# A change to a kernel

A Trainium2 kernel in Tile for eight cores. Each change is traced through the code before it is run; then its result is given, and at the end why.

## The inputs

From the reference program:

~~~python
kernel_name = 'mk_adj_preln_d2_adj_r2_3afb1b'
~~~

The reference program's inputs, by name, type and shape, before any split over the cores:

~~~text
x: bfloat16 [32, 256, 128]
adj: bfloat16 [32, 256, 256]
L0_gnn_w_se: bfloat16 [3, 128]
L0_gnn_b_se: bfloat16 [3]
L0_gnn_conv1_w: bfloat16 [128, 128, 1]
L0_gnn_bn1_g: bfloat16 [128]
L0_gnn_bn1_b: bfloat16 [128]
L0_gnn_bn1_m: bfloat16 [128]
L0_gnn_bn1_v: bfloat16 [128]
L0_gnn_conv2_w: bfloat16 [128, 128, 17]
L0_gnn_bn2_g: bfloat16 [128]
L0_gnn_bn2_b: bfloat16 [128]
L0_gnn_bn2_m: bfloat16 [128]
L0_gnn_bn2_v: bfloat16 [128]
L0_gnn_w_msg: bfloat16 [128, 128]
L0_gnn_b_msg: bfloat16 [128]
L0_gnn_w_ih: bfloat16 [384, 256]
L0_gnn_b_ih: bfloat16 [384]
L0_gnn_w_hh: bfloat16 [384, 128]
L0_gnn_b_hh: bfloat16 [384]
L1_gnn_W_a: bfloat16 [128, 128]
L1_gnn_bias: bfloat16 [1, 128]
~~~

## The kernel

This version passes the check below.

~~~python
import concourse.bass as bass
import concourse.tile as tile
from concourse import mybir
F32 = mybir.dt.float32
BF = mybir.dt.bfloat16
ALU = mybir.AluOpType
ACTF = mybir.ActivationFunctionType
ROWS = ("core_a", "core_b", "hbm")
G = 4
NEG = -9000000000000000.0 * 2.5
def input_shard_spec():
    return {"x": (ROWS, None, None), "adj": (ROWS, None, None)}
def kernel(tc, ins, outs):
    nc = tc.nc
    out = outs[0]
    ins = {k: (v[:] if not isinstance(v, bass.AP) else v) for k, v in ins.items()}
    out = out[:] if not isinstance(out, bass.AP) else out
    V, S, P, T = nc.vector, nc.scalar, nc.gpsimd, nc.tensor
    from contextlib import ExitStack
    with ExitStack() as es:
        cst = es.enter_context(tc.sbuf_pool(name="cst", bufs=1))
        wk = es.enter_context(tc.sbuf_pool(name="wk", bufs=4))
        ps = es.enter_context(tc.psum_pool(name="ps", bufs=4))
        psg = es.enter_context(tc.psum_pool(name="psg", bufs=2))
        xs = cst.tile([128, G, 2, 128], BF, name="xs")
        xv = ins["x"].rearrange("g (p b) d -> p g b d", b=2)
        adj = cst.tile([128, G, 2, 256], BF, name="adj")
        av = ins["adj"].rearrange("g (p b) m -> p g b m", b=2)
        vecs = cst.tile([128, 128], BF, name="vecs")
        w2 = cst.tile([128, 128, 17], BF, name="w2")
        c1w = cst.tile([128, 128], BF, name="c1w")
        msgw = cst.tile([128, 128], BF, name="msgw")
        wih = cst.tile([128, 3, 256], BF, name="wih")
        whh = cst.tile([128, 3, 128], BF, name="whh")
        wa = cst.tile([128, 128], BF, name="wa")
        gbias = cst.tile([128, 512], BF, name="gbias")
        mbias = cst.tile([128, 4, 128], BF, name="mbias")
        biasb = cst.tile([128, 128], BF, name="biasb")
        ident = cst.tile([128, 128], BF, name="ident")
        half = cst.tile([128, 128], BF, name="half")
        ones = cst.tile([128, 128], BF, name="ones")
        nhalf = cst.tile([128, 8], F32, name="nhalf")
        c1p = cst.tile([128, G, 2, 136], BF, name="c1p")
        U = cst.tile([128, 8, 128], BF, name="U")
        W = cst.tile([128, 8, 128], BF, name="W")
        def L(n):
            return ins["L0_gnn_" + n]
        V.memset(vecs[:], 0.0)
        V.memset(ident[:], 1.0)
        V.memset(nhalf[:], -0.5)
        nc.sync.dma_start(out=xs[:, 0:2], in_=xv[:, 0:2])
        nc.scalar.dma_start(out=c1w[:], in_=L("conv1_w").rearrange("o i k -> o (i k)"))
        nc.sync.dma_start(out=xs[:, 2:4], in_=xv[:, 2:4])
        nc.scalar.dma_start(out=msgw[:], in_=L("w_msg"))
        nc.sync.dma_start(out=vecs[8:11, :], in_=L("w_se"))
        P.affine_select(out=ident[:], in_=ident[:], compare_op=ALU.is_equal, fill=0.0, base=0, pattern=[[-1, 128]], channel_multiplier=1)
        for i, n in enumerate(["bn1_g", "bn2_g", "bn1_v", "bn2_v", "bn1_m", "bn2_m", "bn1_b", "bn2_b"]):
            eng = P if i % 2 else (nc.sync if i % 4 else nc.scalar)
            eng.dma_start(out=vecs[i : i + 1, :], in_=L(n)[None, :])
        nc.scalar.dma_start(out=w2[:], in_=L("conv2_w"))
        nc.sync.dma_start(out=adj[:, 0:2], in_=av[:, 0:2])
        V.memset(mbias[:], 0.0)
        V.memset(gbias[:], 0.0)
        nc.sync.dma_start(out=mbias[0:1, 0, :], in_=L("b_msg")[None, :])
        nc.scalar.dma_start(out=wih[:], in_=L("w_ih").rearrange("(t p) i -> p t i", p=128))
        nc.sync.dma_start(out=whh[:], in_=L("w_hh").rearrange("(t p) i -> p t i", p=128))
        nc.sync.dma_start(out=adj[:, 2:4], in_=av[:, 2:4])
        nc.sync.dma_start(out=gbias[0:1, 0:384], in_=L("b_ih")[None, :])
        nc.sync.dma_start(out=gbias[1:2, 0:256], in_=L("b_hh")[None, 0:256])
        nc.sync.dma_start(out=gbias[1:2, 384:512], in_=L("b_hh")[None, 256:384])
        nc.sync.dma_start(out=wa[:], in_=ins["L1_gnn_W_a"])
        nc.sync.dma_start(out=biasb[:], in_=ins["L1_gnn_bias"].to_broadcast((128, 128)))
        V.memset(ones[:], 1.0)
        V.memset(U[:], 0.0)
        V.memset(W[:], 0.0)
        V.memset(U[:, :, 11:13], -1.0)
        V.memset(W[:, :, 9:11], -1.0)
        V.memset(c1p[:, :, :, 0:4], 0.0)
        V.memset(c1p[:, :, :, 132:136], 0.0)
        P.tensor_scalar(out=half[:], in0=ident[:], scalar1=0.5, scalar2=0.0, op0=ALU.mult, op1=ALU.add)
        vt = cst.tile([128, 8], F32, name="vt")
        wseT = cst.tile([128, 3], BF, name="wseT")
        sc = cst.tile([128, 2], F32, name="sc")
        tmp2 = cst.tile([128, 2], F32, name="tmp2")
        bb = cst.tile([128, 2], F32, name="bb")
        wT1 = cst.tile([128, 2, 128], BF, name="wT1")
        w2T = cst.tile([128, 17, 128], BF, name="w2T")
        gT = cst.tile([128, 3, 3, 128], BF, name="gT")
        def prep_small():
            wps = ps.tile([128, 3, 128], BF, tag="ps", name="wps")
            T.transpose(wps[:, 0, :], c1w[:], ident[:])
            T.transpose(wps[:, 1, :], msgw[:], ident[:])
            S.copy(out=wT1[:], in_=wps[:, 0:2, :])
            T.transpose(wps[:, 2, :], vecs[:], ident[:])
            V.tensor_copy(out=vt[:], in_=wps[:, 2, 0:8])
            V.tensor_copy(out=wseT[:], in_=wps[:, 2, 8:11])
            P.tensor_scalar(out=tmp2[:], in0=vt[:, 2:4], scalar1=1e-5, scalar2=None, op0=ALU.add)
            P.tensor_tensor(out=tmp2[:], in0=tmp2[:], in1=nhalf[:, 0:2], op=ALU.pow)
            P.tensor_tensor(out=sc[:], in0=vt[:, 0:2], in1=tmp2[:], op=ALU.mult)
            P.tensor_tensor(out=bb[:], in0=vt[:, 4:6], in1=sc[:], op=ALU.mult)
            P.tensor_tensor(out=bb[:], in0=vt[:, 6:8], in1=bb[:], op=ALU.subtract)
            V.tensor_copy(out=mbias[0:1, 1:4, :], in_=mbias[0:1, 0:1, :].to_broadcast((1, 3, 128)))
        def prep_w2():
            V.tensor_scalar(out=w2[:], in0=w2[:], scalar1=sc[:, 1:2], scalar2=None, op0=ALU.mult)
            for k0 in (0, 6, 12):
                n = min(6, 17 - k0)
                p2 = ps.tile([128, 6, 128], BF, tag="ps", name="p2")
                for k in range(n):
                    T.transpose(p2[:, k, :], w2[:, :, k0 + k], ident[:])
                V.tensor_copy(out=w2T[:, k0 : k0 + n, :], in_=p2[:, 0:n, :])
        def prep_gru():
            for s in range(3):
                p2 = ps.tile([128, 3, 128], BF, tag="ps", name="p2g")
                for t in range(3):
                    src = whh[:, t, :] if s == 2 else wih[:, t, s * 128 : (s + 1) * 128]
                    T.transpose(p2[:, t, :], src, ident[:])
                S.copy(out=gT[:, s], in_=p2[:])
        h0 = cst.tile([128, G, 2, 128], BF, name="h0")
        hT = cst.tile([128, G, 2, 128], BF, name="hT")
        xcT = cst.tile([128, G, 2, 128], BF, name="xcT")
        nmT = cst.tile([128, G, 2, 128], BF, name="nmT")
        msg = cst.tile([128, G, 2, 128], BF, name="msg")
        x1 = cst.tile([128, G, 2, 128], BF, name="x1")
        x1m = cst.tile([128, G, 2, 128], BF, name="x1m")
        h2 = cst.tile([128, G, 2, 129], BF, name="h2")
        h2b = cst.tile([128, G, 2, 129], BF, name="h2b")
        mb = cst.tile([128, G, 2, 2, 128], BF, name="mb")
        UT = cst.tile([128, 2, 8, 128], BF, name="UT")
        y = [cst.tile([128, 2, 256], BF, name=f"y{q}") for q in range(2)]
        V.memset(h2b[:, :, :, 128:129], 1.0)
        def layernorm(src, dst, key):
            st = wk.tile([128, 4, 6], F32, tag="st" + key, name="st")
            mv = wk.tile([128, 4, 2], F32, tag="mv" + key, name="mv")
            rs = wk.tile([128, 4, 1], F32, tag="rs" + key, name="rs")
            for i in range(4):
                V.bn_stats(out=st[:, i, :], in_=src(i))
            for i in range(4):
                V.bn_aggr(out=mv[:, i, :], in_=st[:, i, :])
            P.tensor_scalar(out=rs[:], in0=mv[:, :, 1:2], scalar1=1e-5, scalar2=None, op0=ALU.add)
            P.tensor_tensor(out=rs[:], in0=rs[:], in1=nhalf[:, 0:4].unsqueeze(2), op=ALU.pow)
            yield
            for i in range(4):
                V.tensor_scalar(out=dst(i), in0=src(i), scalar1=mv[:, i, 0:1], scalar2=rs[:, i, :], op0=ALU.subtract, op1=ALU.mult)
        def pair(q):
            g0 = 2 * q
            gs = slice(g0, g0 + 2)
            bs = slice(4 * q, 4 * q + 4)
            yield from layernorm(lambda i: xs[:, g0 + i // 2, i % 2, :], lambda i: h0[:, g0 + i // 2, i % 2, :], "a")
            V.tensor_scalar(out=h0[:, gs], in0=h0[:, gs], scalar1=0.0, scalar2=None, op0=ALU.max)
            yield
            hp = ps.tile([128, 2, 2, 128], BF, tag="ps", name="hp")
            for g in range(2):
                for b in range(2):
                    T.transpose(hp[:, g, b, :], h0[:, g0 + g, b, :], ident[:])
            V.tensor_copy(out=hT[:, gs], in_=hp[:])
            yield
            sp = ps.tile([128, 4, 3], F32, tag="ps", name="sp")
            for i in range(4):
                T.matmul(sp[:, i, :], lhsT=hT[:, g0 + i // 2, i % 2, :], rhs=wseT[:], start=True, stop=True)
            sf = wk.tile([128, 4, 3], F32, name="sf")
            V.tensor_copy(out=sf[:], in_=sp[:])
            cp = ps.tile([128, 2, 2, 128], F32, tag="ps", name="cp")
            T.matmul(cp[:], lhsT=wT1[:, 0, :], rhs=hT[:, gs], start=True, stop=True)
            S.activation(out=c1p[:, gs, :, 4:132], in_=cp[:], func=ACTF.Relu, bias=bb[:, 0:1], scale=sc[:, 0:1])
            uv = U[:, bs, 0:9].rearrange("p n (r j) -> p n r j", j=3)
            wv = W[:, bs, 0:9].rearrange("p n (r j) -> p n r j", j=3)
            for r in (0, 2):
                P.tensor_copy(out=uv[:, :, r, :], in_=sf[:])
            sq = wk.tile([128, 4, 3], F32, name="sq")
            sqs = wk.tile([128, 4, 1], F32, name="sqs")
            V.tensor_tensor(out=sq[:], in0=sf[:], in1=sf[:], op=ALU.mult)
            V.tensor_reduce(out=sqs[:], in_=sq[:], axis=mybir.AxisListType.X, op=ALU.add)
            P.tensor_tensor(out=uv[:, :, 1, :], in0=sf[:], in1=uv[:, :, 0, :], op=ALU.subtract)
            V.tensor_scalar(out=wv[:, :, 0:2, :], in0=uv[:, :, 0:1, :].to_broadcast((128, 4, 2, 3)), scalar1=2.0, scalar2=None, op0=ALU.mult)
            V.tensor_scalar(out=wv[:, :, 2, :], in0=uv[:, :, 1, :], scalar1=2.0, scalar2=None, op0=ALU.mult)
            V.tensor_copy(out=U[:, bs, 9:10], in_=sqs[:])
            V.tensor_tensor(out=U[:, bs, 10:11], in0=sqs[:], in1=U[:, bs, 9:10], op=ALU.subtract)
            V.tensor_copy(out=W[:, bs, 11:13], in_=U[:, bs, 9:11])
            yield
            mp = ps.tile([128, 2, 2, 128], F32, tag="ps", name="mp")
            T.matmul(mp[:], lhsT=ones[:], rhs=mbias[:], start=True, stop=True)
            for i in range(4):
                T.matmul(mp[:, i // 2, i % 2, :], lhsT=hT[:, g0 + i // 2, i % 2, :], rhs=wT1[:, 1, :], start=False, stop=True, skip_group_check=True)
            S.activation(out=msg[:, gs], in_=mp[:], func=ACTF.Relu)
            yield
            up = ps.tile([128, 2, 4, 128], BF, tag="ps", name="up")
            for i in range(4):
                T.transpose(up[:, 0, i, :], U[:, 4 * q + i, :], ident[:])
                T.transpose(up[:, 1, i, :], W[:, 4 * q + i, :], ident[:])
            V.tensor_copy(out=UT[:, :, bs, :], in_=up[:])
            yield
            sTs = []
            for g in (g0, g0 + 1):
                dp = ps.tile([128, 2, 256], F32, tag="ps", name="dp")
                for bm in range(2):
                    T.matmul(dp[:, bm, :], lhsT=UT[:, 0, 2 * g + bm, :], rhs=UT[:, 1, 2 * g : 2 * g + 2, :], start=True, stop=True)
                a0 = wk.tile([128, 2, 256], BF, name="a0")
                S.activation(out=a0[:], in_=dp[:], func=ACTF.Exp)
                ap = ps.tile([128, 2, 2, 128], BF, tag="ps", name="ap")
                avw = adj[:, g].rearrange("p b (m c) -> p b c m", c=2)
                for bm in range(2):
                    for b in range(2):
                        T.transpose(ap[:, bm, b, :], avw[:, b, bm, :], ident[:])
                sT = wk.tile([128, 2, 256], BF, name="sT")
                V.tensor_tensor(out=sT[:], in0=a0[:], in1=ap[:].rearrange("p c b m -> p c (b m)"), op=ALU.mult)
                sTs.append(sT)
                P.tensor_scalar(out=mb[:, g].rearrange("p b c m -> p b m c"), in0=adj[:, g].rearrange("p b (m c) -> p b m c", c=2), scalar1=0.0, scalar2=NEG, op0=ALU.is_le, op1=ALU.mult)
                yield
            np_ = ps.tile([128, 2, 256], F32, tag="ps", name="np_")
            for g in range(2):
                for bm in range(2):
                    T.matmul(np_[:, g, :], lhsT=msg[:, g0 + g, bm, :], rhs=sTs[g][:, bm, :], start=(bm == 0), stop=(bm == 1))
            S.copy(out=nmT[:, gs].rearrange("p g b n -> p g (b n)"), in_=np_[:])
            yield
            if q == 0:
                prep_w2()
            cp = ps.tile([128, 2, 2, 128], F32, tag="ps", name="cp2")
            for b in range(2):
                T.matmul(cp[:, :, b, :], lhsT=ident[:], rhs=hT[:, gs, b, :], start=True, stop=False)
                for k in range(17):
                    s = b + k - 8
                    T.matmul(cp[:, :, b, :], lhsT=w2T[:, k, :], rhs=c1p[:, gs, s % 2, 4 + s // 2 : 132 + s // 2], start=False, stop=(k == 16))
            S.activation(out=xcT[:, gs], in_=cp[:], func=ACTF.Relu, bias=bb[:, 1:2])
            yield
            if q == 0:
                prep_gru()
            st = []
            for g in (g0, g0 + 1):
                gp = psg.tile([128, 2, 512], F32, name="gp")
                for b in range(2):
                    o = gp[:, b, :]
                    T.matmul(o, lhsT=ones[:], rhs=gbias[:], start=True, stop=True)
                    T.matmul(o[:, 0:256], lhsT=hT[:, g, b, :], rhs=gT[:, 2, 0:2, :], start=False, stop=False, skip_group_check=True)
                    T.matmul(o[:, 384:512], lhsT=hT[:, g, b, :], rhs=gT[:, 2, 2, :], start=False, stop=True, skip_group_check=True)
                    T.matmul(o[:, 0:384], lhsT=nmT[:, g, b, :], rhs=gT[:, 1], start=False, stop=False, skip_group_check=True)
                    T.matmul(o[:, 0:384], lhsT=xcT[:, g, b, :], rhs=gT[:, 0], start=False, stop=True, skip_group_check=True)
                trz = wk.tile([128, 2, 256], BF, name="trz")
                S.activation(out=trz[:], in_=gp[:, :, 0:256], func=ACTF.Tanh, scale=0.5)
                qq = wk.tile([128, 2, 128], BF, name="qq")
                V.scalar_tensor_tensor(out=qq[:], in0=trz[:, :, 0:128], scalar=1.0, in1=gp[:, :, 384:512], op0=ALU.add, op1=ALU.mult)
                st.append((g, gp, trz, qq))
                yield
            for g, gp, trz, qq in st:
                for b in range(2):
                    T.matmul(gp[:, b, 256:384], lhsT=half[:], rhs=qq[:, b, :], start=False, stop=True, skip_group_check=True)
                nn = wk.tile([128, 2, 128], BF, name="nn")
                S.activation(out=nn[:], in_=gp[:, :, 256:384], func=ACTF.Tanh)
                z = wk.tile([128, 2, 128], BF, name="z")
                V.tensor_scalar(out=z[:], in0=trz[:, :, 128:256], scalar1=0.5, scalar2=0.5, op0=ALU.mult, op1=ALU.add)
                u = wk.tile([128, 2, 128], BF, name="u")
                V.tensor_tensor(out=u[:], in0=h0[:, g], in1=nn[:], op=ALU.subtract)
                xn = wk.tile([128, 2, 128], BF, name="xn")
                P.tensor_tensor(out=xn[:], in0=xs[:, g], in1=nn[:], op=ALU.add)
                V.tensor_tensor(out=u[:], in0=u[:], in1=z[:], op=ALU.mult)
                V.tensor_tensor(out=x1[:, g], in0=u[:], in1=xn[:], op=ALU.add)
            yield
            yield from layernorm(lambda i: x1[:, g0 + i // 2, i % 2, :], lambda i: h2[:, g0 + i // 2, i % 2, 0:128], "b")
            yield
            tp = ps.tile([128, 2, 2, 128], BF, tag="ps", name="tp")
            for i in range(4):
                T.transpose(tp[:, i // 2, i % 2, :], h2[:, g0 + i // 2, i % 2, 0:128], ident[:])
            h2T = wk.tile([128, 2, 256], BF, name="h2T")
            V.tensor_scalar(out=h2T[:], in0=tp[:].rearrange("p g b n -> p g (b n)"), scalar1=0.0, scalar2=None, op0=ALU.max)
            for g in (g0, g0 + 1):
                V.scalar_tensor_tensor(out=h2b[:, g, :, 0:128], in0=h2[:, g, :, 0:128], scalar=0.0, in1=biasb[:].unsqueeze(1).to_broadcast((128, 2, 128)), op0=ALU.max, op1=ALU.add)
            P.tensor_scalar(out=x1m[:, gs], in0=x1[:, gs], scalar1=1.0, scalar2=-1.0, op0=ALU.mult, op1=ALU.add)
            yield
            xpp = ps.tile([128, 2, 256], F32, tag="ps", name="xpp")
            T.matmul(xpp[:], lhsT=wa[:], rhs=h2T[:], start=True, stop=True)
            xpT = wk.tile([128, 2, 256], BF, name="xpT")
            S.copy(out=xpT[:], in_=xpp[:])
            xp = ps.tile([128, 2, 2, 128], F32, tag="ps", name="xp")
            for i in range(4):
                T.matmul(xp[:, i // 2, i % 2, :], lhsT=h2T[:, i // 2, (i % 2) * 128 : (i % 2) * 128 + 128], rhs=wa[:], start=True, stop=True)
            xpn = wk.tile([128, 2, 2, 128], BF, name="xpn")
            V.tensor_copy(out=xpn[:], in_=xp[:])
            yield
            ms = wk.tile([128, 4], F32, name="ms")
            rm = wk.tile([128, 4], F32, name="rm")
            for g in range(2):
                a1 = ps.tile([128, 2, 256], F32, tag="ps", name="a1")
                for b in range(2):
                    T.matmul(a1[:, b, :], lhsT=xpT[:, g, b * 128 : (b + 1) * 128], rhs=xpT[:, g, :], start=True, stop=True)
                junk = wk.tile([128, 256], BF, name="junk")
                for b in range(2):
                    S.activation(out=junk[:], in_=a1[:, b, :], func=ACTF.Square, accum_out=ms[:, 2 * g + b : 2 * g + b + 1])
            P.tensor_tensor(out=rm[:], in0=ms[:], in1=nhalf[:, 0:4], op=ALU.pow)
            yield
            xq = wk.tile([128, 2, 2, 128], BF, name="xq")
            for i in range(4):
                V.tensor_scalar(out=xq[:, i // 2, i % 2, :], in0=xpn[:, i // 2, i % 2, :], scalar1=rm[:, i : i + 1], scalar2=None, op0=ALU.mult)
            tq = ps.tile([128, 2, 2, 128], BF, tag="ps", name="tq")
            for i in range(4):
                T.transpose(tq[:, i // 2, i % 2, :], xq[:, i // 2, i % 2, :], ident[:])
            xqT = wk.tile([128, 2, 256], BF, name="xqT")
            V.tensor_copy(out=xqT[:], in_=tq[:].rearrange("p g b n -> p g (b n)"))
            yield
            ps_ = []
            for g in range(2):
                a2 = ps.tile([128, 2, 256], F32, tag="ps", name="a2")
                a3 = ps.tile([128, 2, 256], F32, tag="ps", name="a3")
                for b in range(2):
                    T.matmul(a2[:, b, :], lhsT=xqT[:, g, b * 128 : (b + 1) * 128], rhs=xqT[:, g, :], start=True, stop=True)
                for b in range(2):
                    T.matmul(a3[:, b, :], lhsT=ident[:], rhs=mb[:, g0 + g, b].rearrange("p c m -> p (c m)"), start=True, stop=False)
                    T.matmul(a3[:, b, :], lhsT=xqT[:, g, b * 128 : (b + 1) * 128], rhs=xqT[:, g, :], start=False, stop=True)
                e = wk.tile([128, 2, 256], F32, name="e")
                S.activation(out=e[:], in_=a2[:], func=ACTF.Abs, scale=1.5)
                t = wk.tile([128, 2, 256], F32, name="t")
                nmx = wk.tile([128, 2], F32, name="nmx")
                p_ = wk.tile([128, 2, 256], BF, name="p_")
                for b in range(2):
                    V.tensor_tensor_reduce(out=t[:, b, :], in0=e[:, b, :], in1=a3[:, b, :], scale=-0.4, scalar=3.0e38, op0=ALU.add, op1=ALU.min, accum_out=nmx[:, b : b + 1])
                for b in range(2):
                    S.activation(out=p_[:, b, :], in_=t[:, b, :], func=ACTF.Exp, bias=nmx[:, b : b + 1], scale=-1.0)
                ps_.append(p_)
                yield
            pTs = []
            for g in range(2):
                pt = ps.tile([128, 2, 2, 128], BF, tag="ps", name="pt")
                for b in range(2):
                    for c in range(2):
                        T.transpose(pt[:, c, b, :], ps_[g][:, b, c * 128 : (c + 1) * 128], ident[:])
                pT = wk.tile([128, 2, 2, 128], BF, name="pT")
                V.tensor_copy(out=pT[:], in_=pt[:])
                pTs.append(pT)
            yield
            for g in range(2):
                op = ps.tile([128, 2, 129], F32, tag="ps", name="op")
                for b in range(2):
                    for c in range(2):
                        T.matmul(op[:, b, :], lhsT=pTs[g][:, c, b, :], rhs=h2b[:, g0 + g, c, :], start=(c == 0), stop=(c == 1))
                rd = wk.tile([128, 2, 1], F32, name="rd")
                V.reciprocal(rd[:], op[:, :, 128:129])
                ex = wk.tile([128, 2, 128], BF, name="ex")
                rl = wk.tile([128, 2, 128], BF, name="rl")
                for b in range(2):
                    S.activation(out=ex[:, b, :], in_=op[:, b, 0:128], func=ACTF.Exp, scale=rd[:, b, :])
                    V.tensor_scalar(out=rl[:, b, :], in0=op[:, b, 0:128], scalar1=rd[:, b, :], scalar2=0.0, op0=ALU.mult, op1=ALU.max)
                V.tensor_tensor(out=rl[:], in0=rl[:], in1=x1m[:, g0 + g], op=ALU.add)
                V.scalar_tensor_tensor(out=y[q][:, g, :].rearrange("p (b d) -> p b d", b=2), in0=ex[:], scalar=1.0, in1=rl[:], op0=ALU.min, op1=ALU.add)
                yield
            send(q)
        every = [cst.tile([128, 8, 512], BF, name=f"every{q}") for q in range(2)]
        ov = out.rearrange("(r g) (p b) d -> p r g (b d)", r=8, b=2)
        def send(q):
            with tc.collective(replica_groups=[list(range(8))], shared_outs=[every[q][:]], sems=1) as cc:
                (recv,) = cc.sems
                inc = cc.remote_dma_broadcast_einops(every[q][:], y[q][:].rearrange("p g f -> p (g f)"), remote_sem=recv, repeat="R p f -> S p R f")
                cc.wait_inc(recv, inc, acquire=[every[q][:]])
            for r in range(0, 8, 4):
                for g in range(2):
                    nc.sync.dma_start(out=ov[:, r : r + 4, 2 * q + g], in_=every[q][:, r : r + 4, g * 256 : (g + 1) * 256])
        prep_small()
        import itertools
        A, B = pair(0), pair(1)
        SKEW = 4
        done = object()
        for _ in range(SKEW):
            next(A)
        alive = [True, True]
        while any(alive):
            for i, gen in enumerate((A, B)):
                if alive[i] and next(gen, done) is done:
                    alive[i] = False
~~~

## The check

Each version is built for the chip and then run in the instruction-level simulator with its race detector on. The run must end, and the outputs must be finite and agree with the reference within bounds. A version can fail by a data race, a semaphore race, a deadlock, NaN or inf, wrong values, a read of memory that it has not written, or a refusal by the build. The simulator fills memory that was never written with NaN and refuses most reads of bytes that still belong to an earlier tile. Tile gives a tile its slot at its first write; tiles of one tag take their slots in the order in which the code first writes them, while other ready work may be reordered; a deadlock over slots is found when the kernel is built.

## Change 1, to the kernel above

~~~diff
--- before.py
+++ after.py
@@ -20,8 +20,7 @@
     with ExitStack() as es:
         cst = es.enter_context(tc.sbuf_pool(name="cst", bufs=1))
         wk = es.enter_context(tc.sbuf_pool(name="wk", bufs=4))
-        ps = es.enter_context(tc.psum_pool(name="ps", bufs=4))
-        psg = es.enter_context(tc.psum_pool(name="psg", bufs=2))
+        ps = es.enter_context(tc.psum_pool(name="ps", bufs=8))
         xs = cst.tile([128, G, 2, 128], BF, name="xs")
         xv = ins["x"].rearrange("g (p b) d -> p g b d", b=2)
         adj = cst.tile([128, G, 2, 256], BF, name="adj")
@@ -33,16 +32,15 @@
         wih = cst.tile([128, 3, 256], BF, name="wih")
         whh = cst.tile([128, 3, 128], BF, name="whh")
         wa = cst.tile([128, 128], BF, name="wa")
-        gbias = cst.tile([128, 512], BF, name="gbias")
-        mbias = cst.tile([128, 4, 128], BF, name="mbias")
+        gbias = cst.tile([2, 512], BF, name="gbias")
+        mbias = cst.tile([1, 128], BF, name="mbias")
         biasb = cst.tile([128, 128], BF, name="biasb")
         ident = cst.tile([128, 128], BF, name="ident")
         half = cst.tile([128, 128], BF, name="half")
-        ones = cst.tile([128, 128], BF, name="ones")
+        ones = cst.tile([2, 128], BF, name="ones")
         nhalf = cst.tile([128, 8], F32, name="nhalf")
         c1p = cst.tile([128, G, 2, 136], BF, name="c1p")
-        U = cst.tile([128, 8, 128], BF, name="U")
-        W = cst.tile([128, 8, 128], BF, name="W")
+        UW = cst.tile([128, 2, 2, 80], BF, name="UW")
         def L(n):
             return ins["L0_gnn_" + n]
         V.memset(vecs[:], 0.0)
@@ -50,31 +48,27 @@
         V.memset(nhalf[:], -0.5)
         nc.sync.dma_start(out=xs[:, 0:2], in_=xv[:, 0:2])
         nc.scalar.dma_start(out=c1w[:], in_=L("conv1_w").rearrange("o i k -> o (i k)"))
-        nc.sync.dma_start(out=xs[:, 2:4], in_=xv[:, 2:4])
+        nc.sync.dma_start(out=vecs[8:11, :], in_=L("w_se"))
         nc.scalar.dma_start(out=msgw[:], in_=L("w_msg"))
-        nc.sync.dma_start(out=vecs[8:11, :], in_=L("w_se"))
         P.affine_select(out=ident[:], in_=ident[:], compare_op=ALU.is_equal, fill=0.0, base=0, pattern=[[-1, 128]], channel_multiplier=1)
         for i, n in enumerate(["bn1_g", "bn2_g", "bn1_v", "bn2_v", "bn1_m", "bn2_m", "bn1_b", "bn2_b"]):
             eng = P if i % 2 else (nc.sync if i % 4 else nc.scalar)
             eng.dma_start(out=vecs[i : i + 1, :], in_=L(n)[None, :])
         nc.scalar.dma_start(out=w2[:], in_=L("conv2_w"))
         nc.sync.dma_start(out=adj[:, 0:2], in_=av[:, 0:2])
-        V.memset(mbias[:], 0.0)
+        nc.sync.dma_start(out=xs[:, 2:4], in_=xv[:, 2:4])
         V.memset(gbias[:], 0.0)
-        nc.sync.dma_start(out=mbias[0:1, 0, :], in_=L("b_msg")[None, :])
+        nc.sync.dma_start(out=mbias[:], in_=L("b_msg")[None, :])
         nc.scalar.dma_start(out=wih[:], in_=L("w_ih").rearrange("(t p) i -> p t i", p=128))
         nc.sync.dma_start(out=whh[:], in_=L("w_hh").rearrange("(t p) i -> p t i", p=128))
-        nc.sync.dma_start(out=adj[:, 2:4], in_=av[:, 2:4])
         nc.sync.dma_start(out=gbias[0:1, 0:384], in_=L("b_ih")[None, :])
         nc.sync.dma_start(out=gbias[1:2, 0:256], in_=L("b_hh")[None, 0:256])
         nc.sync.dma_start(out=gbias[1:2, 384:512], in_=L("b_hh")[None, 256:384])
+        nc.sync.dma_start(out=adj[:, 2:4], in_=av[:, 2:4])
         nc.sync.dma_start(out=wa[:], in_=ins["L1_gnn_W_a"])
         nc.sync.dma_start(out=biasb[:], in_=ins["L1_gnn_bias"].to_broadcast((128, 128)))
         V.memset(ones[:], 1.0)
-        V.memset(U[:], 0.0)
-        V.memset(W[:], 0.0)
-        V.memset(U[:, :, 11:13], -1.0)
-        V.memset(W[:, :, 9:11], -1.0)
+        V.memset(UW[:], -1.0)
         V.memset(c1p[:, :, :, 0:4], 0.0)
         V.memset(c1p[:, :, :, 132:136], 0.0)
         P.tensor_scalar(out=half[:], in0=ident[:], scalar1=0.5, scalar2=0.0, op0=ALU.mult, op1=ALU.add)
@@ -91,15 +85,15 @@
             T.transpose(wps[:, 0, :], c1w[:], ident[:])
             T.transpose(wps[:, 1, :], msgw[:], ident[:])
             S.copy(out=wT1[:], in_=wps[:, 0:2, :])
-            T.transpose(wps[:, 2, :], vecs[:], ident[:])
-            V.tensor_copy(out=vt[:], in_=wps[:, 2, 0:8])
-            V.tensor_copy(out=wseT[:], in_=wps[:, 2, 8:11])
+            wp2 = ps.tile([128, 128], BF, tag="ps", name="wp2")
+            T.transpose(wp2[:], vecs[:], ident[:])
+            V.tensor_copy(out=vt[:], in_=wp2[:, 0:8])
+            V.tensor_copy(out=wseT[:], in_=wp2[:, 8:11])
             P.tensor_scalar(out=tmp2[:], in0=vt[:, 2:4], scalar1=1e-5, scalar2=None, op0=ALU.add)
             P.tensor_tensor(out=tmp2[:], in0=tmp2[:], in1=nhalf[:, 0:2], op=ALU.pow)
-            P.tensor_tensor(out=sc[:], in0=vt[:, 0:2], in1=tmp2[:], op=ALU.mult)
-            P.tensor_tensor(out=bb[:], in0=vt[:, 4:6], in1=sc[:], op=ALU.mult)
-            P.tensor_tensor(out=bb[:], in0=vt[:, 6:8], in1=bb[:], op=ALU.subtract)
-            V.tensor_copy(out=mbias[0:1, 1:4, :], in_=mbias[0:1, 0:1, :].to_broadcast((1, 3, 128)))
+            V.tensor_tensor(out=sc[:], in0=vt[:, 0:2], in1=tmp2[:], op=ALU.mult)
+            V.tensor_tensor(out=bb[:], in0=vt[:, 4:6], in1=sc[:], op=ALU.mult)
+            V.tensor_tensor(out=bb[:], in0=vt[:, 6:8], in1=bb[:], op=ALU.subtract)
         def prep_w2():
             V.tensor_scalar(out=w2[:], in0=w2[:], scalar1=sc[:, 1:2], scalar2=None, op0=ALU.mult)
             for k0 in (0, 6, 12):
@@ -107,9 +101,9 @@
                 p2 = ps.tile([128, 6, 128], BF, tag="ps", name="p2")
                 for k in range(n):
                     T.transpose(p2[:, k, :], w2[:, :, k0 + k], ident[:])
-                V.tensor_copy(out=w2T[:, k0 : k0 + n, :], in_=p2[:, 0:n, :])
+                S.copy(out=w2T[:, k0 : k0 + n, :], in_=p2[:, 0:n, :])
         def prep_gru():
-            for s in range(3):
+            for s in (2, 1, 0):
                 p2 = ps.tile([128, 3, 128], BF, tag="ps", name="p2g")
                 for t in range(3):
                     src = whh[:, t, :] if s == 2 else wih[:, t, s * 128 : (s + 1) * 128]
@@ -121,13 +115,11 @@
         nmT = cst.tile([128, G, 2, 128], BF, name="nmT")
         msg = cst.tile([128, G, 2, 128], BF, name="msg")
         x1 = cst.tile([128, G, 2, 128], BF, name="x1")
-        x1m = cst.tile([128, G, 2, 128], BF, name="x1m")
-        h2 = cst.tile([128, G, 2, 129], BF, name="h2")
-        h2b = cst.tile([128, G, 2, 129], BF, name="h2b")
-        mb = cst.tile([128, G, 2, 2, 128], BF, name="mb")
-        UT = cst.tile([128, 2, 8, 128], BF, name="UT")
+        h2 = cst.tile([128, G, 2, 128], BF, name="h2")
+        h2b = cst.tile([128, G, 2, 128], BF, name="h2b")
+        mb = cst.tile([128, G, 2, 256], BF, name="mb")
+        UT = cst.tile([64, 2, 2, 2, 128], BF, name="UT")
         y = [cst.tile([128, 2, 256], BF, name=f"y{q}") for q in range(2)]
-        V.memset(h2b[:, :, :, 128:129], 1.0)
         def layernorm(src, dst, key):
             st = wk.tile([128, 4, 6], F32, tag="st" + key, name="st")
             mv = wk.tile([128, 4, 2], F32, tag="mv" + key, name="mv")
@@ -144,67 +136,60 @@
         def pair(q):
             g0 = 2 * q
             gs = slice(g0, g0 + 2)
-            bs = slice(4 * q, 4 * q + 4)
             yield from layernorm(lambda i: xs[:, g0 + i // 2, i % 2, :], lambda i: h0[:, g0 + i // 2, i % 2, :], "a")
-            V.tensor_scalar(out=h0[:, gs], in0=h0[:, gs], scalar1=0.0, scalar2=None, op0=ALU.max)
             yield
             hp = ps.tile([128, 2, 2, 128], BF, tag="ps", name="hp")
             for g in range(2):
                 for b in range(2):
                     T.transpose(hp[:, g, b, :], h0[:, g0 + g, b, :], ident[:])
-            V.tensor_copy(out=hT[:, gs], in_=hp[:])
-            yield
-            sp = ps.tile([128, 4, 3], F32, tag="ps", name="sp")
-            for i in range(4):
-                T.matmul(sp[:, i, :], lhsT=hT[:, g0 + i // 2, i % 2, :], rhs=wseT[:], start=True, stop=True)
-            sf = wk.tile([128, 4, 3], F32, name="sf")
-            V.tensor_copy(out=sf[:], in_=sp[:])
+            V.tensor_scalar(out=hT[:, gs], in0=hp[:], scalar1=0.0, scalar2=None, op0=ALU.max)
+            P.tensor_scalar(out=h0[:, gs], in0=h0[:, gs], scalar1=3.0e38, scalar2=0.0, op0=ALU.min, op1=ALU.max)
+            yield
             cp = ps.tile([128, 2, 2, 128], F32, tag="ps", name="cp")
             T.matmul(cp[:], lhsT=wT1[:, 0, :], rhs=hT[:, gs], start=True, stop=True)
             S.activation(out=c1p[:, gs, :, 4:132], in_=cp[:], func=ACTF.Relu, bias=bb[:, 0:1], scale=sc[:, 0:1])
-            uv = U[:, bs, 0:9].rearrange("p n (r j) -> p n r j", j=3)
-            wv = W[:, bs, 0:9].rearrange("p n (r j) -> p n r j", j=3)
-            for r in (0, 2):
-                P.tensor_copy(out=uv[:, :, r, :], in_=sf[:])
-            sq = wk.tile([128, 4, 3], F32, name="sq")
-            sqs = wk.tile([128, 4, 1], F32, name="sqs")
-            V.tensor_tensor(out=sq[:], in0=sf[:], in1=sf[:], op=ALU.mult)
-            V.tensor_reduce(out=sqs[:], in_=sq[:], axis=mybir.AxisListType.X, op=ALU.add)
-            P.tensor_tensor(out=uv[:, :, 1, :], in0=sf[:], in1=uv[:, :, 0, :], op=ALU.subtract)
-            V.tensor_scalar(out=wv[:, :, 0:2, :], in0=uv[:, :, 0:1, :].to_broadcast((128, 4, 2, 3)), scalar1=2.0, scalar2=None, op0=ALU.mult)
-            V.tensor_scalar(out=wv[:, :, 2, :], in0=uv[:, :, 1, :], scalar1=2.0, scalar2=None, op0=ALU.mult)
-            V.tensor_copy(out=U[:, bs, 9:10], in_=sqs[:])
-            V.tensor_tensor(out=U[:, bs, 10:11], in0=sqs[:], in1=U[:, bs, 9:10], op=ALU.subtract)
-            V.tensor_copy(out=W[:, bs, 11:13], in_=U[:, bs, 9:11])
+            if q == 0:
+                prep_w2()
+            sp = ps.tile([128, 2, 2, 3], F32, tag="ps", name="sp")
+            for g in range(2):
+                for b in range(2):
+                    T.matmul(sp[:, b, g, :], lhsT=hT[:, g0 + g, b, :], rhs=wseT[:], start=True, stop=True)
+            uw = UW[:, q, :, 0:64].rearrange("p b (g c) -> p b g c", c=32)
+            V.tensor_copy(out=uw[:, :, :, 6:9], in_=sp[:])
+            V.tensor_copy(out=uw[:, :, :, 15:18], in_=sp[:])
+            qf = wk.tile([128, 2, 2, 3], F32, name="qf")
+            V.scalar_tensor_tensor(out=qf[:], in0=uw[:, :, :, 6:9], scalar=0.5, in1=uw[:, :, :, 6:9], op0=ALU.mult, op1=ALU.mult)
+            V.tensor_copy(out=uw[:, :, :, 9:12], in_=qf[:])
+            V.tensor_tensor(out=uw[:, :, :, 12:15], in0=qf[:], in1=uw[:, :, :, 9:12], op=ALU.subtract)
             yield
             mp = ps.tile([128, 2, 2, 128], F32, tag="ps", name="mp")
-            T.matmul(mp[:], lhsT=ones[:], rhs=mbias[:], start=True, stop=True)
+            T.matmul(mp[:].rearrange("p g b d -> p (g b) d"), lhsT=ones[0:1, :], rhs=mbias[:].unsqueeze(1).to_broadcast((1, 4, 128)), start=True, stop=True)
             for i in range(4):
                 T.matmul(mp[:, i // 2, i % 2, :], lhsT=hT[:, g0 + i // 2, i % 2, :], rhs=wT1[:, 1, :], start=False, stop=True, skip_group_check=True)
             S.activation(out=msg[:, gs], in_=mp[:], func=ACTF.Relu)
             yield
-            up = ps.tile([128, 2, 4, 128], BF, tag="ps", name="up")
-            for i in range(4):
-                T.transpose(up[:, 0, i, :], U[:, 4 * q + i, :], ident[:])
-                T.transpose(up[:, 1, i, :], W[:, 4 * q + i, :], ident[:])
-            V.tensor_copy(out=UT[:, :, bs, :], in_=up[:])
+            up = ps.tile([64, 2, 2, 128], BF, tag="ps", name="up")
+            for u in range(2):
+                for b in range(2):
+                    T.transpose(up[:, u, b, :], UW[:, q, b, 9 * u : 9 * u + 64], ident[:])
+            V.tensor_copy(out=UT[:, q], in_=up[:])
             yield
             sTs = []
-            for g in (g0, g0 + 1):
+            for g in range(2):
                 dp = ps.tile([128, 2, 256], F32, tag="ps", name="dp")
+                r = slice(32 * g, 32 * g + 15)
                 for bm in range(2):
-                    T.matmul(dp[:, bm, :], lhsT=UT[:, 0, 2 * g + bm, :], rhs=UT[:, 1, 2 * g : 2 * g + 2, :], start=True, stop=True)
+                    T.matmul(dp[:, bm, :], lhsT=UT[r, q, 0, bm, :], rhs=UT[r, q, 1], start=True, stop=True)
                 a0 = wk.tile([128, 2, 256], BF, name="a0")
-                S.activation(out=a0[:], in_=dp[:], func=ACTF.Exp)
+                S.activation(out=a0[:], in_=dp[:], func=ACTF.Exp, scale=2.0)
                 ap = ps.tile([128, 2, 2, 128], BF, tag="ps", name="ap")
-                avw = adj[:, g].rearrange("p b (m c) -> p b c m", c=2)
+                avw = adj[:, g0 + g].rearrange("p b (m c) -> p b c m", c=2)
                 for bm in range(2):
                     for b in range(2):
                         T.transpose(ap[:, bm, b, :], avw[:, b, bm, :], ident[:])
                 sT = wk.tile([128, 2, 256], BF, name="sT")
                 V.tensor_tensor(out=sT[:], in0=a0[:], in1=ap[:].rearrange("p c b m -> p c (b m)"), op=ALU.mult)
                 sTs.append(sT)
-                P.tensor_scalar(out=mb[:, g].rearrange("p b c m -> p b m c"), in0=adj[:, g].rearrange("p b (m c) -> p b m c", c=2), scalar1=0.0, scalar2=NEG, op0=ALU.is_le, op1=ALU.mult)
                 yield
             np_ = ps.tile([128, 2, 256], F32, tag="ps", name="np_")
             for g in range(2):
@@ -212,8 +197,6 @@
                     T.matmul(np_[:, g, :], lhsT=msg[:, g0 + g, bm, :], rhs=sTs[g][:, bm, :], start=(bm == 0), stop=(bm == 1))
             S.copy(out=nmT[:, gs].rearrange("p g b n -> p g (b n)"), in_=np_[:])
             yield
-            if q == 0:
-                prep_w2()
             cp = ps.tile([128, 2, 2, 128], F32, tag="ps", name="cp2")
             for b in range(2):
                 T.matmul(cp[:, :, b, :], lhsT=ident[:], rhs=hT[:, gs, b, :], start=True, stop=False)
@@ -226,25 +209,25 @@
                 prep_gru()
             st = []
             for g in (g0, g0 + 1):
-                gp = psg.tile([128, 2, 512], F32, name="gp")
-                for b in range(2):
-                    o = gp[:, b, :]
-                    T.matmul(o, lhsT=ones[:], rhs=gbias[:], start=True, stop=True)
-                    T.matmul(o[:, 0:256], lhsT=hT[:, g, b, :], rhs=gT[:, 2, 0:2, :], start=False, stop=False, skip_group_check=True)
-                    T.matmul(o[:, 384:512], lhsT=hT[:, g, b, :], rhs=gT[:, 2, 2, :], start=False, stop=True, skip_group_check=True)
-                    T.matmul(o[:, 0:384], lhsT=nmT[:, g, b, :], rhs=gT[:, 1], start=False, stop=False, skip_group_check=True)
-                    T.matmul(o[:, 0:384], lhsT=xcT[:, g, b, :], rhs=gT[:, 0], start=False, stop=True, skip_group_check=True)
+                rz = ps.tile([128, 2, 256], F32, tag="ps", name="rz")
+                gn = ps.tile([128, 2, 256], F32, tag="ps", name="gn")
+                T.matmul(rz[:], lhsT=ones[:], rhs=gbias[:, 0:256].unsqueeze(1).to_broadcast((2, 2, 256)), start=True, stop=True)
+                T.matmul(gn[:], lhsT=ones[:], rhs=gbias[:, 256:512].unsqueeze(1).to_broadcast((2, 2, 256)), start=True, stop=True)
+                for i, src in ((2, hT), (1, nmT), (0, xcT)):
+                    for b in range(2):
+                        T.matmul(rz[:, b, :], lhsT=src[:, g, b, :], rhs=gT[:, i, 0:2, :], start=False, stop=(i == 0), skip_group_check=True)
+                        o = gn[:, b, 128:256] if i == 2 else gn[:, b, 0:128]
+                        T.matmul(o, lhsT=src[:, g, b, :], rhs=gT[:, i, 2, :], start=False, stop=(i != 1), skip_group_check=True)
                 trz = wk.tile([128, 2, 256], BF, name="trz")
-                S.activation(out=trz[:], in_=gp[:, :, 0:256], func=ACTF.Tanh, scale=0.5)
+                S.activation(out=trz[:], in_=rz[:], func=ACTF.Tanh, scale=0.5)
                 qq = wk.tile([128, 2, 128], BF, name="qq")
-                V.scalar_tensor_tensor(out=qq[:], in0=trz[:, :, 0:128], scalar=1.0, in1=gp[:, :, 384:512], op0=ALU.add, op1=ALU.mult)
-                st.append((g, gp, trz, qq))
+                V.scalar_tensor_tensor(out=qq[:], in0=trz[:, :, 0:128], scalar=1.0, in1=gn[:, :, 128:256], op0=ALU.add, op1=ALU.mult)
+                st.append((g, gn, trz, qq))
                 yield
-            for g, gp, trz, qq in st:
-                for b in range(2):
-                    T.matmul(gp[:, b, 256:384], lhsT=half[:], rhs=qq[:, b, :], start=False, stop=True, skip_group_check=True)
+            for g, gn, trz, qq in st:
+                T.matmul(gn[:, :, 0:128], lhsT=half[:], rhs=qq[:], start=False, stop=True, skip_group_check=True)
                 nn = wk.tile([128, 2, 128], BF, name="nn")
-                S.activation(out=nn[:], in_=gp[:, :, 256:384], func=ACTF.Tanh)
+                S.activation(out=nn[:], in_=gn[:, :, 0:128], func=ACTF.Tanh)
                 z = wk.tile([128, 2, 128], BF, name="z")
                 V.tensor_scalar(out=z[:], in0=trz[:, :, 128:256], scalar1=0.5, scalar2=0.5, op0=ALU.mult, op1=ALU.add)
                 u = wk.tile([128, 2, 128], BF, name="u")
@@ -254,26 +237,23 @@
                 V.tensor_tensor(out=u[:], in0=u[:], in1=z[:], op=ALU.mult)
                 V.tensor_tensor(out=x1[:, g], in0=u[:], in1=xn[:], op=ALU.add)
             yield
-            yield from layernorm(lambda i: x1[:, g0 + i // 2, i % 2, :], lambda i: h2[:, g0 + i // 2, i % 2, 0:128], "b")
+            yield from layernorm(lambda i: x1[:, g0 + i // 2, i % 2, :], lambda i: h2[:, g0 + i // 2, i % 2, :], "b")
             yield
             tp = ps.tile([128, 2, 2, 128], BF, tag="ps", name="tp")
             for i in range(4):
-                T.transpose(tp[:, i // 2, i % 2, :], h2[:, g0 + i // 2, i % 2, 0:128], ident[:])
+                T.transpose(tp[:, i // 2, i % 2, :], h2[:, g0 + i // 2, i % 2, :], ident[:])
             h2T = wk.tile([128, 2, 256], BF, name="h2T")
             V.tensor_scalar(out=h2T[:], in0=tp[:].rearrange("p g b n -> p g (b n)"), scalar1=0.0, scalar2=None, op0=ALU.max)
-            for g in (g0, g0 + 1):
-                V.scalar_tensor_tensor(out=h2b[:, g, :, 0:128], in0=h2[:, g, :, 0:128], scalar=0.0, in1=biasb[:].unsqueeze(1).to_broadcast((128, 2, 128)), op0=ALU.max, op1=ALU.add)
-            P.tensor_scalar(out=x1m[:, gs], in0=x1[:, gs], scalar1=1.0, scalar2=-1.0, op0=ALU.mult, op1=ALU.add)
             yield
             xpp = ps.tile([128, 2, 256], F32, tag="ps", name="xpp")
             T.matmul(xpp[:], lhsT=wa[:], rhs=h2T[:], start=True, stop=True)
             xpT = wk.tile([128, 2, 256], BF, name="xpT")
             S.copy(out=xpT[:], in_=xpp[:])
-            xp = ps.tile([128, 2, 2, 128], F32, tag="ps", name="xp")
-            for i in range(4):
-                T.matmul(xp[:, i // 2, i % 2, :], lhsT=h2T[:, i // 2, (i % 2) * 128 : (i % 2) * 128 + 128], rhs=wa[:], start=True, stop=True)
-            xpn = wk.tile([128, 2, 2, 128], BF, name="xpn")
-            V.tensor_copy(out=xpn[:], in_=xp[:])
+            xp = ps.tile([128, 4, 128], F32, tag="ps", name="xp")
+            for i in range(4):
+                T.matmul(xp[:, i, :], lhsT=h2T[:, i // 2, (i % 2) * 128 : (i % 2) * 128 + 128], rhs=wa[:], start=True, stop=True)
+            P.tensor_scalar(out=h2[:, gs], in0=h2[:, gs], scalar1=3.0e38, scalar2=0.0, op0=ALU.min, op1=ALU.max)
+            P.tensor_tensor(out=h2b[:, gs].rearrange("p g b d -> p (g b) d"), in0=h2[:, gs].rearrange("p g b d -> p (g b) d"), in1=biasb[:].unsqueeze(1).to_broadcast((128, 4, 128)), op=ALU.add)
             yield
             ms = wk.tile([128, 4], F32, name="ms")
             rm = wk.tile([128, 4], F32, name="rm")
@@ -281,17 +261,18 @@
                 a1 = ps.tile([128, 2, 256], F32, tag="ps", name="a1")
                 for b in range(2):
                     T.matmul(a1[:, b, :], lhsT=xpT[:, g, b * 128 : (b + 1) * 128], rhs=xpT[:, g, :], start=True, stop=True)
-                junk = wk.tile([128, 256], BF, name="junk")
-                for b in range(2):
-                    S.activation(out=junk[:], in_=a1[:, b, :], func=ACTF.Square, accum_out=ms[:, 2 * g + b : 2 * g + b + 1])
+                junk = wk.tile([128, 2, 256], BF, name="junk")
+                for b in range(2):
+                    S.activation(out=junk[:, b, :], in_=a1[:, b, :], func=ACTF.Square, accum_out=ms[:, 2 * g + b : 2 * g + b + 1])
             P.tensor_tensor(out=rm[:], in0=ms[:], in1=nhalf[:, 0:4], op=ALU.pow)
-            yield
-            xq = wk.tile([128, 2, 2, 128], BF, name="xq")
-            for i in range(4):
-                V.tensor_scalar(out=xq[:, i // 2, i % 2, :], in0=xpn[:, i // 2, i % 2, :], scalar1=rm[:, i : i + 1], scalar2=None, op0=ALU.mult)
+            if True:
+                V.tensor_scalar(out=mb[:, gs], in0=adj[:, gs], scalar1=0.0, scalar2=NEG, op0=ALU.is_le, op1=ALU.mult)
+            yield
+            xq = wk.tile([128, 4, 128], BF, name="xq")
+            V.tensor_tensor(out=xq[:], in0=xp[:], in1=rm[:].unsqueeze(2).to_broadcast((128, 4, 128)), op=ALU.mult)
             tq = ps.tile([128, 2, 2, 128], BF, tag="ps", name="tq")
             for i in range(4):
-                T.transpose(tq[:, i // 2, i % 2, :], xq[:, i // 2, i % 2, :], ident[:])
+                T.transpose(tq[:, i // 2, i % 2, :], xq[:, i, :], ident[:])
             xqT = wk.tile([128, 2, 256], BF, name="xqT")
             V.tensor_copy(out=xqT[:], in_=tq[:].rearrange("p g b n -> p g (b n)"))
             yield
@@ -302,43 +283,44 @@
                 for b in range(2):
                     T.matmul(a2[:, b, :], lhsT=xqT[:, g, b * 128 : (b + 1) * 128], rhs=xqT[:, g, :], start=True, stop=True)
                 for b in range(2):
-                    T.matmul(a3[:, b, :], lhsT=ident[:], rhs=mb[:, g0 + g, b].rearrange("p c m -> p (c m)"), start=True, stop=False)
+                    T.matmul(a3[:, b, :], lhsT=ident[:], rhs=mb[:, g0 + g, b].rearrange("p (m c) -> p c m", c=2), start=True, stop=False)
                     T.matmul(a3[:, b, :], lhsT=xqT[:, g, b * 128 : (b + 1) * 128], rhs=xqT[:, g, :], start=False, stop=True)
                 e = wk.tile([128, 2, 256], F32, name="e")
                 S.activation(out=e[:], in_=a2[:], func=ACTF.Abs, scale=1.5)
                 t = wk.tile([128, 2, 256], F32, name="t")
                 nmx = wk.tile([128, 2], F32, name="nmx")
+                den = wk.tile([128, 2, 1], F32, name="den")
+                rd = wk.tile([128, 2, 1], F32, name="rd")
                 p_ = wk.tile([128, 2, 256], BF, name="p_")
                 for b in range(2):
                     V.tensor_tensor_reduce(out=t[:, b, :], in0=e[:, b, :], in1=a3[:, b, :], scale=-0.4, scalar=3.0e38, op0=ALU.add, op1=ALU.min, accum_out=nmx[:, b : b + 1])
                 for b in range(2):
-                    S.activation(out=p_[:, b, :], in_=t[:, b, :], func=ACTF.Exp, bias=nmx[:, b : b + 1], scale=-1.0)
-                ps_.append(p_)
+                    S.activation(out=p_[:, b, :], in_=t[:, b, :], func=ACTF.Exp, bias=nmx[:, b : b + 1], scale=-1.0, accum_out=den[:, b, :])
+                V.reciprocal(rd[:], den[:])
+                ps_.append((p_, rd))
                 yield
             pTs = []
             for g in range(2):
                 pt = ps.tile([128, 2, 2, 128], BF, tag="ps", name="pt")
                 for b in range(2):
                     for c in range(2):
-                        T.transpose(pt[:, c, b, :], ps_[g][:, b, c * 128 : (c + 1) * 128], ident[:])
+                        T.transpose(pt[:, c, b, :], ps_[g][0][:, b, c * 128 : (c + 1) * 128], ident[:])
                 pT = wk.tile([128, 2, 2, 128], BF, name="pT")
                 V.tensor_copy(out=pT[:], in_=pt[:])
                 pTs.append(pT)
             yield
             for g in range(2):
-                op = ps.tile([128, 2, 129], F32, tag="ps", name="op")
+                op = ps.tile([128, 2, 128], F32, tag="ps", name="op")
                 for b in range(2):
                     for c in range(2):
                         T.matmul(op[:, b, :], lhsT=pTs[g][:, c, b, :], rhs=h2b[:, g0 + g, c, :], start=(c == 0), stop=(c == 1))
-                rd = wk.tile([128, 2, 1], F32, name="rd")
-                V.reciprocal(rd[:], op[:, :, 128:129])
+                o = wk.tile([128, 2, 128], BF, name="o")
+                V.tensor_tensor(out=o[:], in0=op[:], in1=ps_[g][1][:].to_broadcast((128, 2, 128)), op=ALU.mult)
                 ex = wk.tile([128, 2, 128], BF, name="ex")
-                rl = wk.tile([128, 2, 128], BF, name="rl")
-                for b in range(2):
-                    S.activation(out=ex[:, b, :], in_=op[:, b, 0:128], func=ACTF.Exp, scale=rd[:, b, :])
-                    V.tensor_scalar(out=rl[:, b, :], in0=op[:, b, 0:128], scalar1=rd[:, b, :], scalar2=0.0, op0=ALU.mult, op1=ALU.max)
-                V.tensor_tensor(out=rl[:], in0=rl[:], in1=x1m[:, g0 + g], op=ALU.add)
-                V.scalar_tensor_tensor(out=y[q][:, g, :].rearrange("p (b d) -> p b d", b=2), in0=ex[:], scalar=1.0, in1=rl[:], op0=ALU.min, op1=ALU.add)
+                S.activation(out=ex[:], in_=o[:], func=ACTF.Exp)
+                V.tensor_scalar(out=ex[:], in0=ex[:], scalar1=1.0, scalar2=-1.0, op0=ALU.min, op1=ALU.add)
+                V.tensor_tensor(out=ex[:], in0=ex[:], in1=o[:], op=ALU.max)
+                V.tensor_tensor(out=y[q][:, g, :].rearrange("p (b d) -> p b d", b=2), in0=ex[:], in1=x1[:, g0 + g], op=ALU.add)
                 yield
             send(q)
         every = [cst.tile([128, 8, 512], BF, name=f"every{q}") for q in range(2)]
~~~

### Trace

1. Hunks in order.
 - Pools: `psg` goes, and `ps` gets `bufs=8`.
 - `gbias` becomes [2,512], `mbias` [1,128] and `ones` [2,128]. `UW` [128,2,2,80] replaces U and W.
 - DMAs are reordered. Memsets become `V.memset(UW[:], -1.0)`.
 - `prep_small`: `wp2` is a tile of its own, sc/bb move to V, and the mbias copy goes. `prep_w2` evacuates on S. `prep_gru` runs in order 2, 1, 0.
 - x1m goes. h2 and h2b are 128 wide, `mb` is [128,G,2,256], `UT` is [64,2,2,2,128].
 - `pair`: relu moves after the transpose; a distance term with K=15; broadcast biases; `rz`/`gn` replace `gp`; `xp` stays in PSUM; the mask moves to V; `den` comes from accum_out; the ELU is rewritten.

2. PSUM space. Eight slots of one 2 KiB bank fill 16 KiB exactly. Largest tiles: dp, rz, gn, a1, a2, a3 at 2×256×4 = 2048 B; p2 at 6×128×2 = 1536 B; xp at 4×128×4 = 2048 B. Every tile is one bank, so the space fits.

3. Do eight shared slots deadlock? A new tile needs one of the eight slots free at its first write. Segments per pair, with tiles first written:
 - 3: hp. 4: cp, (p2×3), sp. 5: mp. 6: up. 7 and 8: dp, ap each. 9: np_. 10: cp2.
 - 11: (p2g×3), rz, gn. 12: rz, gn. 13 to 15: none. 16: tp. 17: xpp, xp. 18: a1, a1. 19: tq. 20 and 21: a2, a3. 22: pt, pt. 23 and 24: op.
 
 With `SKEW = 4`, A runs segment n+4 before B's n. Early trip: A4 writes five tiles, all drained within the segment. Middle trip: gn0 is k in A11; B7 gives k+1, k+2; A12 gives k+3, k+4; B8 gives k+5, k+6. A13 then finishes gn0 through `S.activation(out=nn[:]...`. B9's np_ is k+7 and B10's cp2 is k+8, both after that release in the code. For B's gn0 (B11 follows A15): A16 tp, B12 two, A17 two give k+5, then B13 releases it. No cycle here.

4. `xp` is now held over two yields. In A: xp is k in A17, B13 writes none, A18 writes k+1 and k+2, B14 none, and A19's xq reads it before tq. In B: A22 pt×2, B18 a1×2, A23 op, giving k+5, then B19 reads it. Last trips: B20 to B24 hold at most two or three live tiles. The slot question closes.

5. SBUF rings of four: rd is held from segment 20 to 24. A makes two and B makes two (B20 comes after A24), so four requests fill four slots without reuse. trz, qq, sT and p_ count likewise, two per pair.

6. Distance algebra. Per g block of 32 columns: 0–5 hold −1, 6–8 s, 9–11 q high, 12–14 q low, 15–17 s, 18–31 −1, with q = 0.5·s². The u=0 transpose takes columns 0–63 and u=1 takes 9–72, inside 80. Rows `slice(32 * g, 32 * g + 15)`: the u=0 rows are [−1×6, s, qh, ql], and the u=1 rows are columns 9–23: [qh, ql, s, −1×6]. The product is s·s' − Σq' − Σq = −0.5·d², and `scale=2.0` gives exp(−d²), as before. For g=1 the u=1 rows are columns 41–55, where 50–55 stay −1. Everything read is covered by the memset or by the V copies.

7. Is s in one bf16 too coarse? The earlier code split s into high and low parts. Now q is computed from the same rounded `uw[:, :, :, 6:9]`, with a high and a low part, so d is a difference of rounded values and the diagonal stays near zero. The relative error of s is at most 2^-8, like the bf16 hT that produces it. A few tenths of a percent of |s| enters d; moderate for exp, bounds unseen. A small risk stays.

8. Legality of K=15: lhsT and rhs both start at partition 0 or 32, allowed row positions. dp for g=0 and g=1 are separate live tiles, so the two row tiles do not share a bank, the case the Trainium skill's PSUM page warns of. Each dp's two matmuls use one row tile.

9. K=1 and K=2 bias matmuls. mp: lhsT [1,128], rhs broadcast to (1,4,128), out [128,4,128], 512 columns, start=True. It sets all 512 columns' bits, so later start=False matmuls add. They start at row 0, and the Trainium skill states that matmuls start and complete in program order. rz and gn: rhs (2,2,256), same. gn columns 0–127 take `gbias` 256–383 (b_ih n, row 1 zero by memset); 128–255 take 384–511 (b_hh n). hT goes to the second half, nmT and xcT to the first. Correct. The late `half` matmul has start=False and adds 0.5(1+tanh)·gn hidden to the first half.

10. Relu moves. hT = max(hp, 0), where hp comes from unclamped h0; the P clamp of h0 follows the transposes and precedes the GRU's read, and Tile tracks that WAR. h2T clamps in the same way. h2b is the clamped h2 plus biasb. P touches only SBUF in all of these.

11. Mask: `mb` keeps adj's (m c) order, and the matmul reads "p (m c) -> p c m", giving column c·128+m, the layout of xqT's (b n). The earlier code reordered at the write instead. A 256-element strided moving operand is an access pattern within dims. V writes mb in segment 18, read in 20.

12. Normaliser: den sums exp along both c halves for each b, 256 values, replacing the ones column of h2b. It is F32, written per b and then inverted. o = op·rd has one PSUM input. xq likewise reads xp from PSUM and rm from SBUF.

13. ELU: for o>0, min(exp,1)−1 = 0 and max gives o; for o<0, exp(o)−1 ≥ o. Adding x1 equals the old min(exp,1)+relu+x1−1.

14. prep: `wp2` columns 0–7 go to vt and 8–10 to wseT; sc on V waits for tmp2 from P through Tile. In prep_w2 sc exists already, and w2T is complete (6+6+5) before cp2. prep_gru fills all of gT before rz reads it.

15. Weighing: slots, layouts, bias rows and written bytes all close. The riskiest new access is `lhsT=UT[r, q, 0, bm, :]` with its windowed columns, closed by `V.memset(UW[:], -1.0)` and the 9-column shift. What remains is the rounding of s. The forecast is that it passes.

Verdict before the run: it passes the check (chance of passing: 84 in 100).

### Result

The version was refused by the build.

~~~text
AssertionError: scalar_tensor_tensor: in0 lowers to [[320, 128], [80, 2], [32, 2], [1, 3]], which has 3 free dimensions of more than one element; the compiler back end takes at most two besides the partition dimension (contiguous dimensions merge: slice or rearrange the operand so that they do, or issue one scalar_tensor_tensor per outer index) (the compiler back end: "ScalarTensorTensor instruction requires 2D or 3D inputs")
~~~

## Trying a fix

The build refuses operand `in0` of a `scalar_tensor_tensor`. A row of `UW` holds 2·2·80 = 320 elements, so `[320, 128]` is the partition dimension. Of `uw[:, :, :, 6:9]`, `[80, 2]` is b, `[32, 2]` is g and `[1, 3]` the three columns. A step of 32 over runs of three, and 80 over two blocks of 32, leave gaps, so nothing merges and three free dimensions stand where two are allowed. The added line that computes `qf` sets this off; its `in1` is the same view. A repair must drop one dimension and keep the product: one instruction per b does so, while another layout would disturb the transposes. The other printed call, for `qq`, has two free dimensions per operand.

~~~diff
--- before.py
+++ after.py
@@ -159,5 +159,6 @@
             V.tensor_copy(out=uw[:, :, :, 15:18], in_=sp[:])
             qf = wk.tile([128, 2, 2, 3], F32, name="qf")
-            V.scalar_tensor_tensor(out=qf[:], in0=uw[:, :, :, 6:9], scalar=0.5, in1=uw[:, :, :, 6:9], op0=ALU.mult, op1=ALU.mult)
+            for b in range(2):
+                V.scalar_tensor_tensor(out=qf[:, b], in0=uw[:, b, :, 6:9], scalar=0.5, in1=uw[:, b, :, 6:9], op0=ALU.mult, op1=ALU.mult)
             V.tensor_copy(out=uw[:, :, :, 9:12], in_=qf[:])
             V.tensor_tensor(out=uw[:, :, :, 12:15], in0=qf[:], in1=uw[:, :, :, 9:12], op=ALU.subtract)
~~~

With b fixed, both inputs lower to `[32, 2], [1, 3]` beside the partitions, and the two halves fill `qf` with the values intended. No tile or slot is added. What the refusal may have hidden weighs more: the `tensor_tensor` into columns 12:15 still has three free dimensions, likely allowed for that instruction, and the broadcast bias matmuls, eight shared slots and rounding of s have not run yet. A pass is more likely than not. Chance of passing: 77 in 100.

The patched version passed the check.

The pass confirms that the build takes the product in two instructions, one per b, and that the unsplit `tensor_tensor` into `12:15` was accepted; the patched version was not run on a chip. The patch cures the fault for the check and gives up only the single instruction. "A repair must drop one dimension" is too strong: a `tensor_tensor` product of the three-dimensional views, then a scale by 0.5, is another candidate, which no run tested. Nor need another layout disturb the transposes: with the b blocks 64 columns apart and at least nine columns of -1 after the last, b and g would merge to `[32, 4]`, and the columns that a shifted window takes from the next block would land in rows 55 to 63, which no distance matmul reads.

## Why change 1 failed

The deciding rule comes from the message: after contiguous dimensions merge, an operand of `scalar_tensor_tensor` may keep at most two free dimensions of more than one element. Before the change the squares came from `V.tensor_tensor(out=sq[:], in0=sf[:], in1=sf[:], op=ALU.mult)` on an unpadded tile whose free dimensions merge, so no `scalar_tensor_tensor` read a padded layout here.

On a chip. The build refuses this version, so no program exists and nothing reaches a chip.

The trace in hindsight. No step counted the dimensions of the new vector operands. Step 7 quoted `uw[:, :, :, 6:9]` and weighed only its rounding; step 6 used the padding of 80 only to show that columns 9 to 72 fit; step 8 tested legality for the K=15 matmuls alone.

A contrast was printed. Every `scalar_tensor_tensor` of the starting kernel, such as the one with `in0=trz[:, :, 0:128]`, has operands of at most two free dimensions. A broadcast with three, `uv[:, :, 0:1, :].to_broadcast((128, 4, 2, 3))`, stood only on a `tensor_scalar`. A view that passes on one instruction did not vouch for another: in the patched version the `tensor_tensor` into `12:15` keeps three free dimensions and passes. The limit itself is printed only in the message.

The slots of steps 3 to 5, the column algebra of step 6 and the rounding of step 7 did not stop the patched version from passing. Step 15 named `lhsT=UT[r, q, 0, bm, :]` as the riskiest new access and left only the rounding of s open, while the legality of the `uw` operand was open too.

To carry over. When a change adds a `scalar_tensor_tensor` or gives one a new view, padded or broadcast views above all, write out each operand's step and count pairs, drop those of count one, merge only those with non-zero steps where outer step equals inner step times inner count, and require at most two free dimensions to remain.
